# A change to a kernel

A Trainium2 kernel in Tile for eight cores. Each change is traced through the code before it is run; then its result is given, and at the end why.

## The inputs

From the reference program:

~~~python
kernel_name = 'mk_adaln_d2_jaxref_r8_fe2360'
~~~

The reference program's inputs, by name, type and shape, before any split over the cores:

~~~text
L0_attn_x: bfloat16 [8, 512, 128]
L0_attn_w_qkv: bfloat16 [384, 128]
L0_attn_w_proj: bfloat16 [128, 128]
L0_attn_b_proj: bfloat16 [128]
L0_ffn_gamma: bfloat16 [128]
L0_ffn_beta: bfloat16 [128]
L0_ffn_Wg: bfloat16 [8, 128]
L0_ffn_W1: bfloat16 [8, 128, 512]
L0_ffn_b1: bfloat16 [8, 512]
L0_ffn_W2: bfloat16 [8, 512, 128]
L0_ffn_b2: bfloat16 [8, 128]
L0_c: bfloat16 [8, 128]
L0_wmod: bfloat16 [128, 768]
L1_attn_Wq: bfloat16 [128, 128]
L1_attn_bq: bfloat16 [128]
L1_attn_Wk: bfloat16 [128, 128]
L1_attn_bk: bfloat16 [128]
L1_attn_Wv: bfloat16 [128, 1024]
L1_attn_bv: bfloat16 [1024]
L1_attn_gamma: bfloat16 [128]
L1_attn_beta: bfloat16 [128]
L1_ffn_gate_w: bfloat16 [8, 128]
L1_ffn_expert_w: bfloat16 [8, 128, 128]
L1_c: bfloat16 [8, 128]
L1_wmod: bfloat16 [128, 768]
~~~

## The kernel

This version passes the check below.

~~~python
import contextlib
import concourse.tile as tile
from concourse import mybir
import concourse.bass as bass
F32 = mybir.dt.float32
BF = mybir.dt.bfloat16
U32 = mybir.dt.uint32
I32 = mybir.dt.int32
A = mybir.AluOpType
AF = mybir.ActivationFunctionType
ET = mybir.EngineType
X = mybir.AxisListType.X
R8 = ("core_a", "core_b", "hbm")
NoSync = mybir.DependencyInfo(mybir.DependencyClass.NoSync, mybir.DependencyReason.DATA)
def input_shard_spec():
    return {
        "L0_attn_x": (R8, None, None),
        "L0_c": (R8, None),
        "L1_c": (R8, None),
    }
def kernel(tc, ins, outs):
    nc = tc.nc
    V, S, G, T, Y = nc.vector, nc.scalar, nc.gpsimd, nc.tensor, nc.sync
    with contextlib.ExitStack() as st:
        sp = st.enter_context(tc.sbuf_pool(name="sb", bufs=1))
        def sb(shape, dt, name):
            return sp.tile(shape, dt, name=name)
        def after(first, then):
            tc.add_manual_dep(then.ins, first.ins.name, NoSync, reason="order")
        S.preload_act_table_set("natural_log_exp_and_others")
        xt = sb([128, 4, 128], BF, "xt")
        cc_ = sb([128, 2], BF, "cc_")
        wmod = sb([128, 2, 768], BF, "wmod")
        wqkv = sb([128, 3, 128], BF, "wqkv")
        wpr = sb([128, 128], BF, "wpr")
        W1 = sb([128, 8, 512], BF, "W1")
        W2 = sb([128, 8, 4, 128], BF, "W2")
        rows = sb([8, 2, 128], BF, "rows")
        b1r = sb([1, 4096], BF, "b1r")
        b2r = sb([8, 128], BF, "b2r")
        colb = sb([128, 6], BF, "colb")
        bvc = sb([128, 8], BF, "bvc")
        wq = sb([128, 3, 128], BF, "wq")
        wv = sb([128, 1024], BF, "wv")
        ew = sb([128, 8, 128], BF, "ew")
        def col(i, n):
            G.dma_start(out=colb[:, i:i + 1], in_=ins[n].rearrange("(d a) -> d a", a=1))
        Y.dma_start(out=cc_[:, 0:1], in_=ins["L0_c"].rearrange("a d -> d a"))
        S.dma_start(out=xt[:], in_=ins["L0_attn_x"][0].rearrange("(c p) d -> p c d", p=128))
        Y.dma_start(out=wmod[:, 0, :], in_=ins["L0_wmod"][:, :])
        Y.dma_start(out=wqkv[:], in_=ins["L0_attn_w_qkv"].rearrange("(j p) d -> p j d", p=128))
        S.dma_start(out=wpr[:], in_=ins["L0_attn_w_proj"][:, :])
        Y.dma_start(out=b1r[:], in_=ins["L0_ffn_b1"].rearrange("(a e) f -> a (e f)", a=1))
        S.dma_start(out=W1[:, 0:4], in_=ins["L0_ffn_W1"][0:4].rearrange("e d f -> d e f"))
        Y.dma_start(out=rows[:, 0, :], in_=ins["L0_ffn_Wg"][:, :])
        Y.dma_start(out=b2r[:], in_=ins["L0_ffn_b2"][:, :])
        S.dma_start(out=W1[:, 4:8], in_=ins["L0_ffn_W1"][4:8].rearrange("e d f -> d e f"))
        Y.dma_start(out=cc_[:, 1:2], in_=ins["L1_c"].rearrange("a d -> d a"))
        Y.dma_start(out=wmod[:, 1, :], in_=ins["L1_wmod"][:, :])
        Y.dma_start(out=W2[:, 0:4], in_=ins["L0_ffn_W2"][0:4].rearrange("e (k p) d -> p e k d", p=128))
        Y.dma_start(out=wv[:], in_=ins["L1_attn_Wv"][:, :])
        Y.dma_start(out=W2[:, 4:8], in_=ins["L0_ffn_W2"][4:8].rearrange("e (k p) d -> p e k d", p=128))
        Y.dma_start(out=wq[:, 0, :], in_=ins["L1_attn_Wq"][:, :])
        Y.dma_start(out=wq[:, 1, :], in_=ins["L1_attn_Wk"][:, :])
        Y.dma_start(out=ew[:], in_=ins["L1_ffn_expert_w"].rearrange("e f h -> f e h"))
        Y.dma_start(out=rows[:, 1, :], in_=ins["L1_ffn_gate_w"][:, :])
        ident = sb([128, 128], BF, "ident")
        V.memset(ident[:], 0.0)
        G.affine_select(out=ident[:], in_=ident[:], pattern=[[-1, 128]], compare_op=A.not_equal, fill=1.0, base=0, channel_multiplier=1)
        for i, n in enumerate(["L0_ffn_gamma", "L0_ffn_beta"]):
            col(i, n)
        mask = sb([128, 128], BF, "mask")
        V.memset(mask[:], 1.0)
        mk3 = mask[:].rearrange("p (b e) -> p b e", e=8)
        G.affine_select(out=mk3, in_=mk3, pattern=[[-8, 16], [0, 8]], compare_op=A.is_ge, fill=0.0, base=0, channel_multiplier=1)
        G.affine_select(out=mk3, in_=mk3, pattern=[[8, 16], [0, 8]], compare_op=A.is_ge, fill=0.0, base=7, channel_multiplier=-1)
        col(4, "L0_attn_b_proj")
        e127 = sb([128, 1], F32, "e127")
        V.memset(e127[:], 0.0)
        G.affine_select(out=e127[:], in_=e127[:], pattern=[[0, 1]], compare_op=A.not_equal, fill=1.0, base=-127, channel_multiplier=1)
        eps = sb([128, 2], F32, "eps")
        V.memset(eps[:, 0:1], 1e-5)
        V.memset(eps[:, 1:2], 1e-6)
        mhalf = sb([128, 2], F32, "mhalf")
        V.memset(mhalf[:], -0.5)
        L127 = sb([128, 128], BF, "L127")
        V.memset(L127[:], 0.0)
        V.memset(L127[:, 127:128], 1.0)
        onesb = sb([128, 128], BF, "onesb")
        V.memset(onesb[:], 1.0)
        iota8 = sb([128, 8], U32, "iota8")
        G.iota(iota8[:], pattern=[[1, 8]], base=0, channel_multiplier=0)
        ph = st.enter_context(contextlib.ExitStack())
        pp = ph.enter_context(tc.psum_pool(name="ps", bufs=1))
        def psb(dt=F32):
            return pp.tile([128, 512], dt, name="b1", tag="b1", bufs=2)
        silh = sb([128, 2, 2], BF, "silh")
        mod = [sb([128, 6], F32, "mod%d" % l) for l in range(2)]
        modp = [sb([128, 2], F32, "modp%d" % l) for l in range(2)]
        gg = [sb([128, 2], F32, "gg%d" % l) for l in range(2)]
        rbb = [sb([128, 2, 128], F32, "rbb%d" % l) for l in range(2)]
        rbg = [sb([128, 128], F32, "rbg%d" % l) for l in range(2)]
        def mod_layer(l):
            sc = sb([128, 2], F32, "sc%d" % l)
            V.tensor_scalar_max(sc[:, 0:1], cc_[:, l:l + 1], -80.0)
            S.activation(out=sc[:, 1:2], in_=sc[:, 0:1], func=AF.Exp, scale=-1.0)
            sd = sb([128, 2], F32, "sd%d" % l)
            V.tensor_scalar_add(sd[:, 0:1], sc[:, 1:2], 1.0)
            V.reciprocal(out=sd[:, 1:2], in_=sd[:, 0:1])
            sil = sb([128, 1], F32, "sil%d" % l)
            V.tensor_tensor(out=sil[:], in0=sd[:, 1:2], in1=cc_[:, l:l + 1], op=A.mult)
            V.tensor_copy(out=silh[:, l, 0:1], in_=sil[:])
            V.tensor_tensor(out=silh[:, l, 1:2], in0=sil[:], in1=silh[:, l, 0:1], op=A.subtract)
            mp = pp.tile([128, 6, 2], F32, name="mp", tag="b1", bufs=2)
            for j in range(6):
                T.matmul(mp[:, j, :], lhsT=wmod[:, l, j * 128:(j + 1) * 128], rhs=silh[:, l, :], start=True, stop=True)
            V.tensor_reduce(out=mod[l][:], in_=mp[:], axis=X, op=A.add)
            V.tensor_scalar_add(modp[l][:], mod[l][:, 1::3], 1.0)
            sg = sb([128, 2], F32, "sg%d" % l)
            V.tensor_scalar(out=sg[:], in0=mod[l][:, 2::3], scalar1=0.0, scalar2=2.0, op0=A.is_ge, op1=A.mult)
            mg = sb([128, 2], F32, "mg%d" % l)
            V.scalar_tensor_tensor(out=mg[:], in0=mod[l][:, 2::3], scalar=-1.0, in1=mod[l][:, 2::3], op0=A.mult, op1=A.max)
            V.tensor_scalar_max(mg[:], mg[:], 0.25)
            V.scalar_tensor_tensor(out=gg[l][:], in0=sg[:], scalar=-1.0, in1=mg[:], op0=A.add, op1=A.mult)
        def mod_rows(l):
            mb = sb([128, 3], BF, "mb%d" % l)
            c0 = 4 - 3 * l
            V.tensor_copy(out=mb[:, 0:1], in_=mod[l][:, c0:c0 + 1])
            V.tensor_copy(out=mb[:, 1:2], in_=mod[l][:, c0 - 1:c0])
            V.tensor_copy(out=mb[:, 2:3], in_=gg[l][:, 1 - l:2 - l])
            pr = psb()
            for i in range(3):
                T.matmul(pr[:, i * 128:(i + 1) * 128], lhsT=mb[:, i:i + 1].to_broadcast([128, 128]), rhs=ident[:], start=True, stop=True)
            V.tensor_scalar_add(rbb[l][:, 0, :], pr[:, 0:128], 1.0)
            S.copy(out=rbb[l][:, 1, :], in_=pr[:, 128:256])
            S.copy(out=rbg[l][:], in_=pr[:, 256:384])
        def stats(src, cs, nm):
            n = len(cs)
            s6 = sb([128, n, 6], F32, nm + "s")
            mv = sb([128, n, 2], F32, nm + "m")
            for i, c in enumerate(cs):
                V.bn_stats(out=s6[:, i, :], in_=src(c))
            for i, c in enumerate(cs):
                V.bn_aggr(out=mv[:, i, :], in_=s6[:, i, :])
            return mv
        def rstd(mv, n, nm, pool=False):
            r = sb([128, n], F32, nm + "r")
            v = sb([128, n], F32, nm + "v")
            if pool:
                G.tensor_scalar(out=v[:], in0=mv[:, :, 1], scalar1=1e-5, scalar2=None, op0=A.add)
                G.tensor_tensor(out=r[:], in0=v[:], in1=mhalf[:, 0:n], op=A.pow)
            else:
                S.activation(out=v[:], in_=mv[:, :, 1], func=AF.Ln, bias=eps[:, 0:1])
                S.activation(out=r[:], in_=v[:], func=AF.Exp, scale=-0.5)
            return r
        mod_layer(0)
        mv = stats(lambda c: xt[:, c, :], range(4), "l0")
        r = rstd(mv, 4, "l0")
        xh = sb([128, 4, 128], BF, "xh")
        for c in range(4):
            mv_last = V.tensor_scalar(out=xh[:, c, :], in0=xt[:, c, :], scalar1=mv[:, c, 0:1], scalar2=r[:, c:c + 1], op0=A.subtract, op1=A.mult)
        wT = sb([128, 3, 128], BF, "wT")
        pw = psb(BF)
        for j in range(3):
            T.transpose(out=pw[:, j * 128:(j + 1) * 128], in_=wqkv[:, j, :], identity=ident[:])
        V.tensor_copy(out=wT[:].rearrange("p a b -> p (a b)"), in_=pw[:, 0:384])
        hT = sb([128, 512], BF, "hT")
        pt = psb(BF)
        for c in range(4):
            T.transpose(out=pt[:, c * 128:(c + 1) * 128], in_=xh[:, c, :], identity=ident[:])
        V.tensor_scalar(out=hT[:], in0=pt[:], scalar1=modp[0][:, 0:1], scalar2=mod[0][:, 0:1], op0=A.mult, op1=A.add)
        def elu1(ps, name):
            e = sb([128, 512], BF, name + "e")
            S.activation(out=e[:], in_=ps[:], func=AF.Relu, scale=-1.0)
            e2 = sb([128, 512], BF, name + "e2")
            S.activation(out=e2[:], in_=e[:], func=AF.Exp, scale=-1.0)
            q = sb([128, 512], BF, name + "r")
            V.tensor_scalar_max(q[:], ps[:], 0.0)
            o = sb([128, 512], BF, name)
            V.tensor_tensor(out=o[:], in0=q[:], in1=e2[:], op=A.add)
            return o
        pk = pp.tile([128, 1024], F32, name="pk", tag="up", bufs=2)
        for c in range(4):
            T.matmul(pk[:, c * 128:(c + 1) * 128], lhsT=hT[:, c * 128:(c + 1) * 128], rhs=wT[:, 1, :], start=True, stop=True)
        for c in range(4):
            T.matmul(pk[:, 512 + c * 128:512 + (c + 1) * 128], lhsT=hT[:, c * 128:(c + 1) * 128], rhs=wT[:, 2, :], start=True, stop=True)
        pq = pp.tile([128, 1024], F32, name="pq", tag="up", bufs=2)
        T.matmul(pq[:, 0:512], lhsT=wT[:, 0, :], rhs=hT[:], start=True, stop=True)
        kf = elu1(pk[:, 0:512], "kf")
        va = sb([128, 4, 129], BF, "va")
        V.memset(va[:, :, 128:129], 1.0)
        S.copy(out=va[:, :, 0:128], in_=pk[:, 512:1024].rearrange("p (c d) -> p c d", c=4))
        pkv = psb()
        for c in range(4):
            T.matmul(pkv[:, 0:129], lhsT=kf[:, c * 128:(c + 1) * 128], rhs=va[:, c, :], start=(c == 0), stop=(c == 3))
        qf = elu1(pq[:, 0:512], "qf")
        kvs = sb([128, 2, 128], BF, "kvs")
        ks = sb([128, 1], F32, "ks")
        V.tensor_copy(out=ks[:], in_=pkv[:, 128:129])
        V.tensor_scalar(out=kvs[:, 1, :], in0=mask[:], scalar1=ks[:], scalar2=None, op0=A.mult)
        V.tensor_tensor(out=kvs[:, 0, :], in0=pkv[:, 0:128], in1=mask[:], op=A.mult)
        mod_rows(0)
        wps = sb([128, 128], BF, "wps")
        V.tensor_scalar(out=wps[:], in0=wpr[:], scalar1=gg[0][:, 0:1], scalar2=None, op0=A.mult)
        pwp = psb(BF)
        T.transpose(out=pwp[:, 0:128], in_=wps[:], identity=ident[:])
        wpT = sb([128, 128], BF, "wpT")
        S.copy(out=wpT[:], in_=pwp[:, 0:128])
        bpd = sb([128, 128], BF, "bpd")
        bpc = sb([128, 1], F32, "bpc")
        V.tensor_tensor(out=bpc[:], in0=gg[0][:, 0:1], in1=colb[:, 4:5], op=A.mult)
        V.tensor_scalar(out=bpd[:], in0=ident[:], scalar1=bpc[:], scalar2=None, op0=A.mult)
        pnd = pp.tile([128, 1024], F32, name="pnd", tag="up", bufs=2)
        x1 = sb([128, 4, 128], F32, "x1")
        z1 = sb([128, 512], F32, "z1")
        z = sb([128, 512], F32, "z")
        oT = sb([128, 512], BF, "oT")
        T.matmul(pnd[:, 512:1024], lhsT=kvs[:, 1, :], rhs=qf[:], start=True, stop=True)
        T.matmul(pnd[:, 0:512], lhsT=kvs[:, 0, :], rhs=qf[:], start=True, stop=True)
        for hf in range(2):
            sl = slice(hf * 256, hf * 256 + 256)
            S.activation(out=z1[:, sl], in_=pnd[:, 512 + hf * 256:768 + hf * 256], func=AF.Ln, bias=eps[:, 1:2])
            S.activation(out=z[:, sl], in_=z1[:, sl], func=AF.Exp, scale=-1.0)
            V.tensor_tensor(out=oT[:, sl], in0=pnd[:, sl], in1=z[:, sl], op=A.mult)
            px = psb()
            for i in range(2):
                c = 2 * hf + i
                T.matmul(px[:, i * 128:(i + 1) * 128], lhsT=onesb[:], rhs=bpd[:], start=True, stop=False)
                T.matmul(px[:, i * 128:(i + 1) * 128], lhsT=oT[:, c * 128:(c + 1) * 128], rhs=wpT[:], start=False, stop=True)
            V.tensor_tensor(out=x1[:, 2 * hf:2 * hf + 2, :], in0=px[:, 0:256].rearrange("p (c d) -> p c d", c=2), in1=xt[:, 2 * hf:2 * hf + 2, :], op=A.add)
        M0_first = []
        def fold_matrix(i, nm):
            gc = sb([128, 2], F32, nm + "g")
            first = V.tensor_copy(out=gc[:, 0:1], in_=colb[:, i:i + 1])
            V.tensor_tensor(out=gc[:, 1:2], in0=gc[:, 0:1], in1=e127[:], op=A.mult)
            m = sb([128, 128], BF, nm)
            V.tensor_scalar(out=m[:], in0=ident[:], scalar1=gc[:, 0:1], scalar2=gc[:, 1:2], op0=A.mult, op1=A.subtract)
            V.tensor_copy(out=m[:, 127:128], in_=colb[:, i + 1:i + 2])
            M0_first.append(first)
            return m
        M0 = fold_matrix(0, "M0")
        after(mv_last, M0_first[0])
        W1f = sb([128, 8, 512], BF, "W1f")
        for e in range(8):
            p = pp.tile([128, 512], F32, name="pf", tag="y", bufs=2)
            T.matmul(p[:], lhsT=M0[:], rhs=W1[:, e, :], start=True, stop=False)
            T.matmul(p[:], lhsT=L127[0:1, :], rhs=b1r[:, e * 512:(e + 1) * 512], start=False, stop=True)
            S.copy(out=W1f[:, e, :], in_=p[:])
        def adaln(xv, l, cs, nm, h, n, pool):
            k = len(cs)
            mv = stats(xv, cs, nm + "a")
            r = rstd(mv, k, nm + "a", pool)
            t1 = sb([128, k, 128], F32, nm + "t")
            for i, c in enumerate(cs):
                V.scalar_tensor_tensor(out=t1[:, i, :], in0=xv(c), scalar=mv[:, i, 0:1], in1=rbb[l][:, 0, :], op0=A.subtract, op1=A.mult)
            for i, c in enumerate(cs):
                V.scalar_tensor_tensor(out=h[:, c, :], in0=t1[:, i, :], scalar=r[:, i:i + 1], in1=rbb[l][:, 1, :], op0=A.mult, op1=A.add)
            mv = stats(lambda c: h[:, c, :], cs, nm + "b")
            r = rstd(mv, k, nm + "b", pool)
            for i, c in enumerate(cs):
                V.tensor_scalar(out=n[:, c, 0:127], in0=h[:, c, 0:127], scalar1=mv[:, i, 0:1], scalar2=r[:, i:i + 1], op0=A.subtract, op1=A.mult)
        def toT(dst, src, cs):
            p = psb(BF)
            for i, c in enumerate(cs):
                T.transpose(out=p[:, i * 128:(i + 1) * 128], in_=src[:, c, :], identity=ident[:])
            V.tensor_copy(out=dst[:, cs[0] * 128:(cs[-1] + 1) * 128], in_=p[:, 0:128 * len(cs)])
        n0 = sb([128, 4, 128], BF, "n0")
        V.memset(n0[:, :, 127:128], 1.0)
        n1 = sb([128, 4, 128], BF, "n1")
        V.memset(n1[:, :, 127:128], 1.0)
        h0 = sb([128, 4, 128], F32, "h0")
        h1 = sb([128, 4, 128], F32, "h1")
        xnT = sb([128, 512], BF, "xnT")
        nT = sb([128, 512], BF, "nT")
        def gate_T(i, dst, m=None):
            p = psb(BF)
            T.transpose(out=p[:, 0:8], in_=rows[:, i, :], identity=ident[0:8, 0:8])
            if m is None:
                V.tensor_copy(out=dst[:], in_=p[:, 0:8])
                return
            t = sb([128, 8], BF, "gateT%d" % i)
            V.tensor_copy(out=t[:], in_=p[:, 0:8])
            p2 = psb()
            T.matmul(p2[:, 0:8], lhsT=m[:], rhs=t[:], start=True, stop=True)
            V.tensor_copy(out=dst[:], in_=p2[:, 0:8])
        x1v = lambda c: x1[:, c, :]
        adaln(x1v, 0, (0, 1), "f0", h0, n0, False)
        toT(xnT, n0, (0, 1))
        adaln(x1v, 0, (2, 3), "f1", h0, n0, False)
        toT(xnT, n0, (2, 3))
        WgT = sb([128, 8], BF, "WgT")
        gate_T(0, WgT, M0)
        pl = pp.tile([128, 4, 8], F32, name="pl", tag="b1", bufs=2)
        for c in range(4):
            T.matmul(pl[:, c, :], lhsT=xnT[:, c * 128:(c + 1) * 128], rhs=WgT[:], start=True, stop=True)
        lg = sb([128, 4, 8], F32, "lg")
        V.tensor_copy(out=lg[:], in_=pl[:])
        m8 = sb([128, 4, 8], F32, "m8")
        i8 = sb([128, 4, 8], U32, "i8")
        for c in range(4):
            V.max(out=m8[:, c, :], in_=lg[:, c, :])
        m8d = sb([128, 4, 8], F32, "m8d")
        V.tensor_tensor(out=m8d[:], in0=m8[:], in1=m8[:, :, 0:1].to_broadcast([128, 4, 8]), op=A.subtract)
        th = sb([128, 4, 8], F32, "th")
        S.activation(out=th[:], in_=m8d[:], func=AF.Tanh, scale=0.5)
        for c in range(4):
            V.max_index(out=i8[:, c, :], in_max=m8[:, c, :], in_values=lg[:, c, :])
        oh1 = sb([128, 4, 8], F32, "oh1")
        oh2 = sb([128, 4, 8], F32, "oh2")
        iob = iota8[:].unsqueeze(1).to_broadcast([128, 4, 8])
        V.tensor_tensor(out=oh1[:], in0=iob, in1=i8[:, :, 0:1].to_broadcast([128, 4, 8]), op=A.is_equal)
        V.tensor_tensor(out=oh2[:], in0=iob, in1=i8[:, :, 1:2].to_broadcast([128, 4, 8]), op=A.is_equal)
        td = sb([128, 4, 8], F32, "td")
        V.tensor_scalar(out=td[:], in0=th[:], scalar1=-1.0, scalar2=1.0, op0=A.mult, op1=A.add)
        V.reciprocal(out=td[:], in_=td[:])
        ex = sb([128, 4, 8], F32, "ex")
        V.scalar_tensor_tensor(out=ex[:], in0=th[:], scalar=1.0, in1=td[:], op0=A.add, op1=A.mult)
        zz = sb([128, 4], F32, "zz")
        V.tensor_reduce(out=zz[:], in_=ex[:], axis=X, op=A.add)
        dn = sb([128, 4], F32, "dn")
        V.tensor_tensor(out=dn[:], in0=ex[:, :, 0], in1=ex[:, :, 1], op=A.add)
        V.scalar_tensor_tensor(out=dn[:], in0=zz[:], scalar=1e-9, in1=dn[:], op0=A.mult, op1=A.add)
        V.reciprocal(out=dn[:], in_=dn[:])
        g12 = sb([128, 4, 2], F32, "g12")
        V.tensor_tensor(out=g12[:], in0=ex[:, :, 0:2], in1=dn[:].unsqueeze(2).to_broadcast([128, 4, 2]), op=A.mult)
        gts = sb([128, 4, 8], F32, "gts")
        ga1 = sb([128, 4, 8], F32, "ga1")
        ga2 = sb([128, 4, 8], F32, "ga2")
        V.tensor_tensor(out=ga1[:], in0=oh1[:], in1=g12[:, :, 0:1].to_broadcast([128, 4, 8]), op=A.mult)
        V.tensor_tensor(out=ga2[:], in0=oh2[:], in1=g12[:, :, 1:2].to_broadcast([128, 4, 8]), op=A.mult)
        V.tensor_tensor(out=gts[:], in0=ga1[:], in1=ga2[:], op=A.add)
        gtb = sb([128, 4, 8], BF, "gtb")
        V.tensor_copy(out=gtb[:], in_=gts[:])
        acc = [sb([128, 128], F32, "acc%d" % c) for c in range(4)]
        hg = sb([128, 4, 128], F32, "hg")
        def scaleW2(e):
            G.tensor_tensor(out=W2[:, e], in0=W2[:, e], in1=rbg[0][:].unsqueeze(1).to_broadcast([128, 4, 128]), op=A.mult)
        scaleW2(0)
        scaleW2(1)
        for a in (0, 2):
            G.tensor_tensor(out=hg[:, a:a + 2, :], in0=h0[:, a:a + 2, :], in1=rbg[0][:].unsqueeze(1).to_broadcast([128, 2, 128]), op=A.mult)
            for c in (a, a + 1):
                G.tensor_tensor(out=acc[c][:], in0=hg[:, c, :], in1=x1[:, c, :], op=A.add)
            if a == 0:
                for e in range(2, 8):
                    scaleW2(e)
        b2s = sb([8, 128], BF, "b2s")
        V.tensor_tensor(out=b2s[:], in0=b2r[:], in1=rbg[0][0:8, :], op=A.mult)
        gT = sb([8, 512], BF, "gT")
        hp = ph.enter_context(tc.sbuf_pool(name="hid", bufs=3))
        hid = {}
        gelus = []
        def up(k, e):
            t = hp.tile([128, 8, 128], BF, name="hidt")
            p = pp.tile([128, 8, 128], F32, name="pu", tag="up", bufs=2)
            if k == 0:
                for q in range(4):
                    T.matmul(p[:, 2 * q:2 * q + 2, :].rearrange("p a b -> p (a b)"), lhsT=W1f[:, e, q * 128:(q + 1) * 128], rhs=xnT[:, 0:256], start=True, stop=True)
            else:
                for q in range(8):
                    T.matmul(p[:, q, :], lhsT=W1f[:, 2 * e + q // 4, (q % 4) * 128:(q % 4) * 128 + 128], rhs=xnT[:, (k + 1) * 128:(k + 2) * 128], start=True, stop=True)
            gelus.append(S.activation(out=t[:], in_=p[:], func=AF.Gelu_apprx_tanh))
            hid[k, e] = t
        def down(k, e):
            t = hid[k, e]
            p = pp.tile([128, 2, 128], F32, name="py", tag="y", bufs=2)
            for i in range(2):
                for q in range(4):
                    if k == 0:
                        T.matmul(p[:, i, :], lhsT=t[:, 2 * q + i, :], rhs=W2[:, e, q, :], start=(q == 0), stop=(q == 3))
                    else:
                        T.matmul(p[:, i, :], lhsT=t[:, 4 * i + q, :], rhs=W2[:, 2 * e + i, q, :], start=(q == 0), stop=(q == 3))
            for i in range(2):
                c, x = (i, e) if k == 0 else (k + 1, 2 * e + i)
                V.scalar_tensor_tensor(out=acc[c][:], in0=p[:, i, :], scalar=gts[:, c, x:x + 1], in1=acc[c][:], op0=A.mult, op1=A.add)
        def b2_add(hf):
            pg = psb(BF)
            for i in range(2):
                T.transpose(out=pg[0:8, i * 128:(i + 1) * 128], in_=gtb[:, 2 * hf + i, :], identity=ident[:])
            V.tensor_copy(out=gT[:, hf * 256:hf * 256 + 256], in_=pg[0:8, 0:256])
            pb = psb()
            for i in range(2):
                c = 2 * hf + i
                T.matmul(pb[:, i * 128:(i + 1) * 128], lhsT=gT[:, c * 128:(c + 1) * 128], rhs=b2s[:], start=True, stop=True)
                V.tensor_tensor(out=acc[c][:], in0=pb[:, i * 128:(i + 1) * 128], in1=acc[c][:], op=A.add)
        up(0, 0)
        for e in range(1, 8):
            up(0, e)
            down(0, e - 1)
            if e == 3:
                b2_add(0)
            if e == 5:
                b2_add(1)
        mod_layer(1)
        mod_rows(1)
        for i, n in ((2, "L1_attn_gamma"), (3, "L1_attn_beta"), (5, "L1_attn_bq")):
            col(i, n)
        M1 = fold_matrix(2, "M1")
        G.dma_start(out=bvc[:], in_=ins["L1_attn_bv"].rearrange("(d k) -> d k", k=8))
        w4 = sb([128, 128, 4], F32, "w4")
        wv3 = wv[:].rearrange("p (a b) -> p a b", b=8)
        G.tensor_tensor(out=w4[:], in0=wv3[:, :, 0:4], in1=wv3[:, :, 4:8], op=A.add)
        w2_ = sb([128, 128, 2], F32, "w2_")
        G.tensor_tensor(out=w2_[:], in0=w4[:, :, 0:2], in1=w4[:, :, 2:4], op=A.add)
        G.tensor_tensor(out=wq[:, 2, :], in0=w2_[:, :, 0], in1=w2_[:, :, 1], op=A.add)
        bvs = sb([128, 1], F32, "bvs")
        V.tensor_reduce(out=bvs[:], in_=bvc[:], axis=X, op=A.add)
        bqf = sb([128, 1], F32, "bqf")
        V.tensor_copy(out=bqf[:], in_=colb[:, 5:6])
        bd = sb([128, 3, 128], BF, "bd")
        V.tensor_scalar(out=bd[:, 0, :], in0=ident[:], scalar1=bqf[:], scalar2=None, op0=A.mult)
        V.memset(bd[:, 1, :], 0.0)
        V.tensor_scalar(out=bd[:, 2, :], in0=ident[:], scalar1=bvs[:], scalar2=None, op0=A.mult)
        pwq = psb()
        T.matmul(pwq[:, 0:384], lhsT=M1[:], rhs=wq[:].rearrange("p a b -> p (a b)"), start=True, stop=False)
        T.matmul(pwq[:, 0:384], lhsT=L127[:], rhs=bd[:].rearrange("p a b -> p (a b)"), start=False, stop=True)
        wqp = sb([128, 2, 8, 32], BF, "wqp")
        V.memset(wqp[:], 0.0)
        G.affine_select(out=wqp[:, 1, :, 16:17], in_=wqp[:, 1, :, 16:17], pattern=[[0, 8], [0, 1]], compare_op=A.not_equal, fill=1.0, base=-127, channel_multiplier=1)
        V.tensor_scalar(out=wqp[:, :, :, 0:16], in0=pwq[:, 0:256].rearrange("p (w h k) -> p w h k", w=2, h=8), scalar1=0.5, scalar2=None, op0=A.mult)
        wvf = sb([128, 128], BF, "wvf")
        S.copy(out=wvf[:], in_=pwq[:, 256:384])
        ews = sb([128, 8, 128], BF, "ews")
        V.tensor_scalar(out=ews[:], in0=ew[:], scalar1=gg[1][:, 1:2], scalar2=None, op0=A.mult)
        dgb = sb([128, 128], F32, "dgb")
        V.tensor_scalar(out=dgb[:], in0=ident[:], scalar1=gg[1][:, 1:2], scalar2=None, op0=A.mult)
        ewT = sb([128, 8, 128], BF, "ewT")
        for hh in range(2):
            p = psb(BF)
            for e in range(4):
                T.transpose(out=p[:, e * 128:(e + 1) * 128], in_=ews[:, hh * 4 + e, :], identity=ident[:])
            V.tensor_tensor(out=ewT[:, hh * 4:hh * 4 + 4, :], in0=p[:].rearrange("p (a b) -> p a b", a=4), in1=dgb[:].unsqueeze(1).to_broadcast([128, 4, 128]), op=A.add)
        M1b = sb([128, 128], BF, "M1b")
        mbe = sb([128, 1], F32, "mbe")
        V.tensor_tensor(out=mbe[:], in0=modp[1][:, 1:2], in1=e127[:], op=A.mult)
        V.tensor_scalar(out=M1b[:], in0=ident[:], scalar1=modp[1][:, 1:2], scalar2=mbe[:], op0=A.mult, op1=A.subtract)
        V.tensor_copy(out=M1b[:, 127:128], in_=mod[1][:, 3:4])
        ewf = sb([128, 8, 128], BF, "ewf")
        for hh in range(2):
            p = psb()
            T.matmul(p[:], lhsT=M1b[:], rhs=ewT[:, hh * 4:hh * 4 + 4, :].rearrange("p a b -> p (a b)"), start=True, stop=True)
            V.tensor_copy(out=ewf[:, hh * 4:hh * 4 + 4, :].rearrange("p a b -> p (a b)"), in_=p[:])
        gwT = sb([128, 8], BF, "gwT")
        gate_T(1, gwT, M1b)
        hsel = sb([128, 2, 8], BF, "hsel")
        V.memset(hsel[:], 1.0)
        G.affine_select(out=hsel[:], in_=hsel[:], pattern=[[128, 2], [-32, 8]], compare_op=A.is_ge, fill=0.0, base=0, channel_multiplier=1)
        G.affine_select(out=hsel[:], in_=hsel[:], pattern=[[-128, 2], [32, 8]], compare_op=A.is_ge, fill=0.0, base=15, channel_multiplier=-1)
        rowm = sb([128, 4], F32, "rowm")
        V.memset(rowm[:], 0.0)
        G.affine_select(out=rowm[:], in_=rowm[:], pattern=[[-32, 4]], compare_op=A.not_equal, fill=1.0, base=-16, channel_multiplier=1)
        rowc = sb([128, 1], F32, "rowc")
        V.tensor_reduce(out=rowc[:], in_=rowm[:], axis=X, op=A.add)
        PIECES = ((0, 1), (2,), (3,))
        BOUND = 40.0
        qq = sb([128, 2, 512], BF, "qq")
        kk = sb([128, 2, 512], BF, "kk")
        sqr = sb([128, 4, 512], BF, "sqr")
        vp = sb([128, 4, 8, 17], BF, "vp")
        V.memset(vp[:, :, :, 16:17], 1.0)
        qsh = sb([128, 1], F32, "qsh")
        ind = sb([128, 34], BF, "ind")
        V.memset(ind[:], 0.0)
        def qkv(k):
            cs = PIECES[k]
            n = 128 * len(cs)
            lo = 128 * cs[0]
            sl = slice(lo, lo + n)
            pqk = {}
            for w in (1, 0):
                p = psb()
                for g in range(2):
                    T.matmul(p[:, g * n:(g + 1) * n], lhsT=wqp[:, w, 4 * g:4 * g + 4, :].rearrange("p a b -> p (a b)"), rhs=nT[:, sl], start=True, stop=True)
                pqk[w] = p
                if w == 1:
                    V.tensor_copy(out=kk[:, :, sl], in_=p[:, 0:2 * n].rearrange("p (g s) -> p g s", g=2))
                elif k > 0:
                    shifted_q(k, p)
                S.activation(out=sqr[:, 2 * w:2 * w + 2, sl], in_=p[:, 0:2 * n].rearrange("p (g s) -> p g s", g=2), func=AF.Square)
            if k == 0:
                pn = pp.tile([8, 2, 256], F32, name="pn", tag="y", bufs=2)
                for w in range(2):
                    for g in range(2):
                        T.matmul(pn[:, w, :], lhsT=hsel[:, g, :], rhs=sqr[:, 2 * w + g, sl], start=(g == 0), stop=(g == 1))
                shift(pn)
                shifted_q(0, pqk[0])
            else:
                pn = pp.tile([128, 2, 8], F32, name="pn", tag="y", bufs=2)
                for w in range(2):
                    for g in range(2):
                        T.matmul(pn[:, w, :], lhsT=sqr[:, 2 * w + g, sl], rhs=hsel[:, g, :], start=(g == 0), stop=(g == 1))
                V.tensor_scalar(out=ind[:, 16 * k - 14:16 * k + 2], in0=pn[:].rearrange("p a b -> p (a b)"), scalar1=BOUND, scalar2=None, op0=A.is_gt)
            pv = psb()
            for i, c in enumerate(cs):
                T.matmul(pv[:, i * 128:(i + 1) * 128], lhsT=nT[:, c * 128:(c + 1) * 128], rhs=wvf[:], start=True, stop=True)
            S.copy(out=vp[:, cs[0]:cs[-1] + 1, :, 0:16], in_=pv[:, 0:n].rearrange("p (c h k) -> p c h k", c=len(cs), h=8))
        def shifted_q(k, p):
            lo, m = 16 * PIECES[k][0], 16 * len(PIECES[k])
            V.tensor_scalar(out=qq[:].rearrange("p g (b a) -> p g b a", b=8)[:, :, :, lo:lo + m], in0=p[:, 0:16 * m].rearrange("p (g a b) -> p g b a", g=2, b=8), scalar1=qsh[:], scalar2=None, op0=A.add)
        def shift(pn):
            nrm = sb([8, 2], F32, "nrm")
            V.tensor_reduce(out=nrm[:], in_=pn[:], axis=X, op=A.max)
            V.tensor_scalar(out=ind[0:8, 0:2], in0=nrm[:], scalar1=BOUND, scalar2=None, op0=A.is_gt)
            nb = sb([8, 1], BF, "nb")
            V.tensor_scalar(out=nb[:], in0=nrm[:, 0:1], scalar1=nrm[:, 1:2], scalar2=0.51, op0=A.add, op1=A.mult)
            pb = psb()
            T.matmul(pb[:, 0:8], lhsT=nb[:].to_broadcast([8, 128]), rhs=ident[0:8, 0:8], start=True, stop=True)
            ngm = sb([128, 1], F32, "ngm")
            V.tensor_reduce(out=ngm[:], in_=pb[:, 0:8], axis=X, op=A.max, negate=True)
            V.tensor_tensor(out=qsh[:], in0=ngm[:], in1=rowc[:], op=A.mult)
        x2v = lambda c: acc[c][:]
        up(1, 0)
        down(0, 7)
        up(1, 1)
        down(1, 0)
        adaln(x2v, 1, PIECES[0], "g0", h1, n1, True)
        up(1, 2)
        down(1, 1)
        up(1, 3)
        down(1, 2)
        toT(nT, n1, PIECES[0])
        up(2, 0)
        down(1, 3)
        up(2, 1)
        down(2, 0)
        adaln(x2v, 1, PIECES[1], "g1", h1, n1, True)
        qkv(0)
        up(2, 2)
        down(2, 1)
        up(2, 3)
        down(2, 2)
        tl = S.preload_act_table_set("natural_log_exp_and_others")
        after(gelus[-1], tl)
        down(2, 3)
        adaln(x2v, 1, PIECES[2], "g2", h1, n1, False)
        toT(nT, n1, PIECES[1])
        qkv(1)
        toT(nT, n1, PIECES[2])
        qkv(2)
        res = [sb([128, 128], BF, "res%d" % c) for c in range(4)]
        every = [sb([128, 8, 128], BF, "every%d" % c) for c in range(4)]
        P = [sb([128, 2, 4, 8, 64], BF, "P%d" % c) for c in range(4)]
        x3n = [sb([128, 128], BF, "x3n%d" % c) for c in range(4)]
        for c in range(4):
            V.memset(x3n[c][:, 127:128], 1.0)
        prp = ph.enter_context(tc.sbuf_pool(name="pr", bufs=2))
        def probs(c, ts, lo, hi):
            g = c // 2
            n = hi - lo
            ps = pp.tile([128, 2, 512], F32, name="sc", tag="up", bufs=2)
            for k, t in enumerate(ts):
                for i in range(2):
                    j = 32 * ((2 * c + i) % 4)
                    T.matmul(ps[:, i, k * 8 * n:(k + 1) * 8 * n], lhsT=kk[j:j + 32, g, t * 128:(t + 1) * 128], rhs=qq[j:j + 32, g, :].rearrange("p (b a) -> p b a", b=8)[:, :, lo:hi], start=True, stop=True, tile_position=(j, 0))
            src = ps[:, :, 0:len(ts) * 8 * n].rearrange("p i (b a) -> p i b a", a=n)
            dst = P[c][:, :, ts[0]:ts[-1] + 1].rearrange("p i t b a -> p i (t b) a")[:, :, :, lo:hi]
            return S.activation(out=dst, in_=src, func=AF.Exp)
        def first_probs():
            return [probs(c, (0, 1), 0, 32) for c in range(4)]
        after(tl, first_probs()[0])
        pfl = psb()
        T.matmul(pfl[0:1, 0:34], lhsT=onesb[:, 0:1], rhs=ind[:], start=True, stop=True)
        fl = sb([1, 1], I32, "fl")
        V.tensor_reduce(out=fl[:], in_=pfl[0:1, 0:34], axis=X, op=A.max)
        rv = nc.values_load(fl[:], engines=[ET.PE, ET.DVE, ET.Activation], min_val=0, max_val=128)
        with tc.If(rv != 0):
            for g in range(2):
                for b in range(4):
                    bs = slice(b * 128, b * 128 + 128)
                    mp4 = prp.tile([128, 4, 32], BF, name="mp4")
                    V.memset(mp4[:], 0.0)
                    for jj in range(2):
                        ps = pp.tile([128, 2, 512], F32, name="scm", tag="up", bufs=2)
                        for i in range(2):
                            j = 32 * (2 * jj + i)
                            T.matmul(ps[:, i, :], lhsT=qq[j:j + 32, g, bs], rhs=kk[j:j + 32, g, :], start=True, stop=True, tile_position=(j, 0))
                        V.tensor_reduce(out=mp4[:, 2 * jj:2 * jj + 2, 16:17].rearrange("p a b -> p (a b)"), in_=ps[:], axis=X, op=A.max, negate=True)
                    pm = psb()
                    T.matmul(pm[:, 0:128], lhsT=mp4[:].rearrange("p a b -> p (a b)"), rhs=ident[:], start=True, stop=True)
                    V.tensor_tensor(out=qq[:, g, bs], in0=pm[:, 0:128], in1=qq[:, g, bs], op=A.add)
            first_probs()
        for c in range(4):
            probs(c, (0, 1), 32, 48)
            probs(c, (2,), 0, 48)
            probs(c, (0, 1, 2), 48, 64)
            probs(c, (3,), 0, 64)
            po = pp.tile([128, 8, 17], F32, name="po", tag="b1", bufs=2)
            for t in range(4):
                for sr in range(8):
                    for i in range(2):
                        T.matmul(po[64 * i:64 * i + 64, sr, :], lhsT=P[c][:, i, t, sr, :], rhs=vp[:, t, 2 * c + i, :], start=(t == 0 and sr == 0), stop=(t == 3 and sr == 7), skip_group_check=True, tile_position=(0, 64 * i))
            rc = prp.tile([128, 8], F32, name="rc")
            V.reciprocal(out=rc[:], in_=po[:, :, 16])
            at = prp.tile([128, 128], F32, name="at")
            V.tensor_tensor(out=at[:].rearrange("p (a b) -> p a b", a=8), in0=po[:, :, 0:16], in1=rc[:].unsqueeze(2).to_broadcast([128, 8, 16]), op=A.mult)
            ag = prp.tile([128, 128], F32, name="ag")
            (G if c < 3 else V).tensor_tensor(out=ag[:], in0=at[:], in1=rbg[1][:], op=A.mult)
            x3 = prp.tile([128, 128], F32, name="x3")
            V.tensor_tensor(out=x3[:], in0=ag[:], in1=acc[c][:], op=A.add)
            mv = stats(lambda c: x3[:], (c,), "o%d" % c)
            r = rstd(mv, 1, "o%d" % c)
            V.tensor_scalar(out=x3n[c][:, 0:127], in0=x3[:, 0:127], scalar1=mv[:, 0, 0:1], scalar2=r[:], op0=A.subtract, op1=A.mult)
            pT = psb(BF)
            T.transpose(out=pT[:, 0:128], in_=x3n[c][:], identity=ident[:])
            xT = prp.tile([128, 128], BF, name="xT")
            V.tensor_copy(out=xT[:], in_=pT[:, 0:128])
            pgt = psb()
            T.matmul(pgt[:, 0:8], lhsT=xT[:], rhs=gwT[:], start=True, stop=True)
            py = []
            for i in range(2):
                pyi = pp.tile([128, 512], F32, name="py", tag="y", bufs=2)
                T.matmul(pyi[:], lhsT=xT[:], rhs=ewf[:, 4 * i:4 * i + 4, :].rearrange("p a b -> p (a b)"), start=True, stop=True)
                py.append(pyi)
            gs = prp.tile([128, 8], F32, name="gs")
            V.tensor_copy(out=gs[:], in_=pgt[:, 0:8])
            gm = prp.tile([128, 8], F32, name="gm")
            V.max(out=gm[:], in_=gs[:])
            gi = prp.tile([128, 8], U32, name="gi")
            V.max_index(out=gi[:], in_max=gm[:], in_values=gs[:])
            oh = prp.tile([128, 8], F32, name="oh")
            V.tensor_tensor(out=oh[:], in0=iota8[:], in1=gi[:, 0:1].to_broadcast([128, 8]), op=A.is_equal)
            ch = [prp.tile([128, 128], F32, name="ch%d" % i) for i in range(2)]
            for e in range(8):
                yv = py[e // 4][:, (e % 4) * 128:(e % 4) * 128 + 128]
                i = e % 2
                if e == 1:
                    V.tensor_scalar(out=ch[1][:], in0=yv, scalar1=oh[:, e:e + 1], scalar2=None, op0=A.mult)
                else:
                    V.scalar_tensor_tensor(out=ch[i][:], in0=yv, scalar=oh[:, e:e + 1], in1=x3[:] if e == 0 else ch[i][:], op0=A.mult, op1=A.add)
            V.tensor_tensor(out=res[c][:], in0=ch[0][:], in1=ch[1][:], op=A.add)
        with tc.collective(replica_groups=[list(range(8))], shared_outs=[e[:] for e in every], sems=4) as cc:
            for c in range(4):
                cc.remote_dma_broadcast_einops(every[c][:], res[c][:], remote_sem=cc.sems[c], repeat="R p f -> S p R f")
                cc.wait_inc(cc.sems[c], 16, acquire=[every[c][:]])
                Y.dma_start(out=outs[0][:, c * 128:(c + 1) * 128, :].rearrange("r p d -> p r d"), in_=every[c][:])
~~~

## The check

Each version is built for the chip and then run in the instruction-level simulator with its race detector on. The run must end, and the outputs must be finite and agree with the reference within bounds. A version can fail by a data race, a semaphore race, a deadlock, NaN or inf, wrong values, a read of memory that it has not written, or a refusal by the build. The simulator fills memory that was never written with NaN and refuses most reads of bytes that still belong to an earlier tile. Tile gives a tile its slot at its first write; tiles of one tag take their slots in the order in which the code first writes them, while other ready work may be reordered; a deadlock over slots is found when the kernel is built.

## Change 1, to the kernel above

~~~diff
--- before.py
+++ after.py
@@ -36,7 +36,8 @@
         W1 = sb([128, 8, 512], BF, "W1")
         W2 = sb([128, 8, 4, 128], BF, "W2")
         rows = sb([8, 2, 128], BF, "rows")
-        b1r = sb([1, 4096], BF, "b1r")
+        b1r = sb([128, 4096], BF, "b1r")
+        V.memset(b1r[:], 0.0)
         b2r = sb([8, 128], BF, "b2r")
         colb = sb([128, 6], BF, "colb")
         bvc = sb([128, 8], BF, "bvc")
@@ -50,7 +51,7 @@
         Y.dma_start(out=wmod[:, 0, :], in_=ins["L0_wmod"][:, :])
         Y.dma_start(out=wqkv[:], in_=ins["L0_attn_w_qkv"].rearrange("(j p) d -> p j d", p=128))
         S.dma_start(out=wpr[:], in_=ins["L0_attn_w_proj"][:, :])
-        Y.dma_start(out=b1r[:], in_=ins["L0_ffn_b1"].rearrange("(a e) f -> a (e f)", a=1))
+        Y.dma_start(out=b1r[0:1, :], in_=ins["L0_ffn_b1"].rearrange("(a e) f -> a (e f)", a=1))
         S.dma_start(out=W1[:, 0:4], in_=ins["L0_ffn_W1"][0:4].rearrange("e d f -> d e f"))
         Y.dma_start(out=rows[:, 0, :], in_=ins["L0_ffn_Wg"][:, :])
         Y.dma_start(out=b2r[:], in_=ins["L0_ffn_b2"][:, :])
@@ -102,7 +103,9 @@
         rbg = [sb([128, 128], F32, "rbg%d" % l) for l in range(2)]
         def mod_layer(l):
             sc = sb([128, 2], F32, "sc%d" % l)
-            V.tensor_scalar_max(sc[:, 0:1], cc_[:, l:l + 1], -80.0)
+            sc_i = V.tensor_scalar_max(sc[:, 0:1], cc_[:, l:l + 1], -80.0)
+            if l == 1:
+                after(x1_i[1], sc_i)
             S.activation(out=sc[:, 1:2], in_=sc[:, 0:1], func=AF.Exp, scale=-1.0)
             sd = sb([128, 2], F32, "sd%d" % l)
             V.tensor_scalar_add(sd[:, 0:1], sc[:, 1:2], 1.0)
@@ -143,6 +146,7 @@
             for i, c in enumerate(cs):
                 V.bn_aggr(out=mv[:, i, :], in_=s6[:, i, :])
             return mv
+        rst_i = []
         def rstd(mv, n, nm, pool=False):
             r = sb([128, n], F32, nm + "r")
             v = sb([128, n], F32, nm + "v")
@@ -151,7 +155,7 @@
                 G.tensor_tensor(out=r[:], in0=v[:], in1=mhalf[:, 0:n], op=A.pow)
             else:
                 S.activation(out=v[:], in_=mv[:, :, 1], func=AF.Ln, bias=eps[:, 0:1])
-                S.activation(out=r[:], in_=v[:], func=AF.Exp, scale=-0.5)
+                rst_i.append(S.activation(out=r[:], in_=v[:], func=AF.Exp, scale=-0.5))
             return r
         mod_layer(0)
         mv = stats(lambda c: xt[:, c, :], range(4), "l0")
@@ -168,7 +172,7 @@
         pt = psb(BF)
         for c in range(4):
             T.transpose(out=pt[:, c * 128:(c + 1) * 128], in_=xh[:, c, :], identity=ident[:])
-        V.tensor_scalar(out=hT[:], in0=pt[:], scalar1=modp[0][:, 0:1], scalar2=mod[0][:, 0:1], op0=A.mult, op1=A.add)
+        hT_i = V.tensor_scalar(out=hT[:], in0=pt[:], scalar1=modp[0][:, 0:1], scalar2=mod[0][:, 0:1], op0=A.mult, op1=A.add)
         def elu1(ps, name):
             e = sb([128, 512], BF, name + "e")
             S.activation(out=e[:], in_=ps[:], func=AF.Relu, scale=-1.0)
@@ -210,24 +214,25 @@
         bpc = sb([128, 1], F32, "bpc")
         V.tensor_tensor(out=bpc[:], in0=gg[0][:, 0:1], in1=colb[:, 4:5], op=A.mult)
         V.tensor_scalar(out=bpd[:], in0=ident[:], scalar1=bpc[:], scalar2=None, op0=A.mult)
-        pnd = pp.tile([128, 1024], F32, name="pnd", tag="up", bufs=2)
+        pden = pp.tile([128, 1024], F32, name="pden", tag="up", bufs=2)
+        pnum = pp.tile([128, 1024], F32, name="pnum", tag="up", bufs=2)
         x1 = sb([128, 4, 128], F32, "x1")
         z1 = sb([128, 512], F32, "z1")
-        z = sb([128, 512], F32, "z")
-        oT = sb([128, 512], BF, "oT")
-        T.matmul(pnd[:, 512:1024], lhsT=kvs[:, 1, :], rhs=qf[:], start=True, stop=True)
-        T.matmul(pnd[:, 0:512], lhsT=kvs[:, 0, :], rhs=qf[:], start=True, stop=True)
+        zh = [sb([128, 256], F32, "z%d" % i) for i in range(2)]
+        oT = [sb([128, 256], BF, "oT%d" % i) for i in range(2)]
+        T.matmul(pden[:, 0:512], lhsT=kvs[:, 1, :], rhs=qf[:], start=True, stop=True)
         for hf in range(2):
-            sl = slice(hf * 256, hf * 256 + 256)
-            S.activation(out=z1[:, sl], in_=pnd[:, 512 + hf * 256:768 + hf * 256], func=AF.Ln, bias=eps[:, 1:2])
-            S.activation(out=z[:, sl], in_=z1[:, sl], func=AF.Exp, scale=-1.0)
-            V.tensor_tensor(out=oT[:, sl], in0=pnd[:, sl], in1=z[:, sl], op=A.mult)
+            T.matmul(pnum[:, hf * 512:hf * 512 + 256], lhsT=kvs[:, 0, :], rhs=qf[:, hf * 256:hf * 256 + 256], start=True, stop=True)
+        S.activation(out=z1[:], in_=pden[:, 0:512], func=AF.Ln, bias=eps[:, 1:2])
+        x1_i = []
+        for hf in range(2):
+            S.activation(out=zh[hf][:], in_=z1[:, hf * 256:hf * 256 + 256], func=AF.Exp, scale=-1.0)
+            V.tensor_tensor(out=oT[hf][:], in0=pnum[:, hf * 512:hf * 512 + 256], in1=zh[hf][:], op=A.mult)
             px = psb()
             for i in range(2):
-                c = 2 * hf + i
                 T.matmul(px[:, i * 128:(i + 1) * 128], lhsT=onesb[:], rhs=bpd[:], start=True, stop=False)
-                T.matmul(px[:, i * 128:(i + 1) * 128], lhsT=oT[:, c * 128:(c + 1) * 128], rhs=wpT[:], start=False, stop=True)
-            V.tensor_tensor(out=x1[:, 2 * hf:2 * hf + 2, :], in0=px[:, 0:256].rearrange("p (c d) -> p c d", c=2), in1=xt[:, 2 * hf:2 * hf + 2, :], op=A.add)
+                T.matmul(px[:, i * 128:(i + 1) * 128], lhsT=oT[hf][:, i * 128:(i + 1) * 128], rhs=wpT[:], start=False, stop=True)
+            x1_i.append(V.tensor_tensor(out=x1[:, 2 * hf:2 * hf + 2, :], in0=px[:, 0:256].rearrange("p (c d) -> p c d", c=2), in1=xt[:, 2 * hf:2 * hf + 2, :], op=A.add))
         M0_first = []
         def fold_matrix(i, nm):
             gc = sb([128, 2], F32, nm + "g")
@@ -239,12 +244,12 @@
             M0_first.append(first)
             return m
         M0 = fold_matrix(0, "M0")
-        after(mv_last, M0_first[0])
+        after(hT_i, M0_first[0])
         W1f = sb([128, 8, 512], BF, "W1f")
         for e in range(8):
             p = pp.tile([128, 512], F32, name="pf", tag="y", bufs=2)
             T.matmul(p[:], lhsT=M0[:], rhs=W1[:, e, :], start=True, stop=False)
-            T.matmul(p[:], lhsT=L127[0:1, :], rhs=b1r[:, e * 512:(e + 1) * 512], start=False, stop=True)
+            T.matmul(p[:], lhsT=L127[:], rhs=b1r[:, e * 512:(e + 1) * 512], start=False, stop=True)
             S.copy(out=W1f[:, e, :], in_=p[:])
         def adaln(xv, l, cs, nm, h, n, pool):
             k = len(cs)
@@ -350,6 +355,7 @@
         hp = ph.enter_context(tc.sbuf_pool(name="hid", bufs=3))
         hid = {}
         gelus = []
+        last_rstd = rst_i[-1]
         def up(k, e):
             t = hp.tile([128, 8, 128], BF, name="hidt")
             p = pp.tile([128, 8, 128], F32, name="pu", tag="up", bufs=2)
@@ -360,6 +366,8 @@
                 for q in range(8):
                     T.matmul(p[:, q, :], lhsT=W1f[:, 2 * e + q // 4, (q % 4) * 128:(q % 4) * 128 + 128], rhs=xnT[:, (k + 1) * 128:(k + 2) * 128], start=True, stop=True)
             gelus.append(S.activation(out=t[:], in_=p[:], func=AF.Gelu_apprx_tanh))
+            if len(gelus) == 1:
+                after(last_rstd, gelus[0])
             hid[k, e] = t
         def down(k, e):
             t = hid[k, e]
@@ -396,6 +404,7 @@
         for i, n in ((2, "L1_attn_gamma"), (3, "L1_attn_beta"), (5, "L1_attn_bq")):
             col(i, n)
         M1 = fold_matrix(2, "M1")
+        after(x1_i[1], M0_first[1])
         G.dma_start(out=bvc[:], in_=ins["L1_attn_bv"].rearrange("(d k) -> d k", k=8))
         w4 = sb([128, 128, 4], F32, "w4")
         wv3 = wv[:].rearrange("p (a b) -> p a b", b=8)
@@ -404,9 +413,11 @@
         G.tensor_tensor(out=w2_[:], in0=w4[:, :, 0:2], in1=w4[:, :, 2:4], op=A.add)
         G.tensor_tensor(out=wq[:, 2, :], in0=w2_[:, :, 0], in1=w2_[:, :, 1], op=A.add)
         bvs = sb([128, 1], F32, "bvs")
-        V.tensor_reduce(out=bvs[:], in_=bvc[:], axis=X, op=A.add)
+        bvs_i = V.tensor_reduce(out=bvs[:], in_=bvc[:], axis=X, op=A.add)
         bqf = sb([128, 1], F32, "bqf")
-        V.tensor_copy(out=bqf[:], in_=colb[:, 5:6])
+        after(x1_i[1], bvs_i)
+        bqf_i = V.tensor_copy(out=bqf[:], in_=colb[:, 5:6])
+        after(x1_i[1], bqf_i)
         bd = sb([128, 3, 128], BF, "bd")
         V.tensor_scalar(out=bd[:, 0, :], in0=ident[:], scalar1=bqf[:], scalar2=None, op0=A.mult)
         V.memset(bd[:, 1, :], 0.0)
~~~

### Trace

1. The hunks, in the diff's order.
- `b1r` grows from `[1, 4096]` to `[128, 4096]` BF and gets `V.memset(b1r[:], 0.0)`. Its DMA now targets `b1r[0:1, :]`.
- `mod_layer` keeps `sc_i` and, for l == 1, orders it behind `x1_i[1]`.
- `rst_i` collects the ScalarE Exp of each non-pool `rstd`.
- `hT_i` is the handle of the instruction that writes `hT`.
- `pnd` becomes `pden` and `pnum`, both tag "up", bufs=2. `z` becomes two `zh` tiles named `"z%d" % i`, and `oT` becomes two tiles named `"oT%d" % i`. There is one Ln over 512 columns, and `x1_i` is collected.
- `M0_first[0]` is ordered behind `hT_i` instead of `mv_last`. The bias matmul uses `L127[:]` and all 128 rows of `b1r`.
- `last_rstd = rst_i[-1]` is taken, and the first gelu is ordered behind it.
- `M0_first[1]`, `bvs_i` and `bqf_i` are ordered behind `x1_i[1]`.

2. `b1r`. `V.memset(b1r[:], 0.0)` writes 128 rows, then the DMA writes row 0. Could the memset land after the DMA? Both are accesses to one tile, and the write-after-write is tracked from the order in the code, so the DMA waits. The Trainium skill (SBUF) gives partitions as dim 0, and a one-row tile already used those bytes on every partition in the allocator, so 8192 bytes per partition were spent before too. Space does not move.

3. The bias matmul: `T.matmul(p[:], lhsT=L127[:], rhs=b1r[:, e * 512:(e + 1) * 512], start=False, stop=True)`. K is now 128. `L127` is 0 except column 127, which is 1 in every row. Output row 127 receives the sum over k of `b1r[k, :]`, that is row 0 plus 127 zeros. Other output rows receive 0. For e = 0 the columns are 0:512, for e = 4 they are 2048:2560, for e = 7 they are 3584:4096. The value is the same as with `L127[0:1, :]`, and every row has a writer.

4. `mod_layer` and `x1_i`. `mod_layer(0)` runs before `x1_i` exists; is the name read? `if l == 1:` shields it. When `mod_layer(1)` is called, after the loop over `up(0, e)`, the list has two entries, and index 1 exists. `x1_i[1]` is a VectorE add and `sc_i` is on VectorE, so a NoSync edge on one queue. `x1` for hf = 1 reads `px` and `xt`, neither of which comes from `mod_layer(1)`, so there is no cycle. The same holds for `M0_first[1]`, `bvs_i` and `bqf_i`: VectorE, later in the code, not ancestors of `x1`.

5. `after(hT_i, M0_first[0])`. `hT_i` needs `pt`, `modp[0]` and `mod[0]`. `M0` is used only by the fold of W1 and by `gate_T(0, ...)`, both later. No cycle.

6. `last_rstd`. At that line the list holds the Exps of l0, f0a, f0b, f1a, f1b, so index -1 is f1b. The first gelu reads `pu` made from `xnT[:, 0:256]` and `W1f`. The f1b Exp needs `h0` chunks 2 and 3, which come from `x1` and `rbb[0]`. Nothing there waits on a gelu or on an "up" slot held by `up(0, 0)`. Both are on ScalarE. Acyclic.

7. PSUM tag "up". First writes come in the order `pk`, `pq`, `pden`, `pnum`, `pu`. `pden` takes the slot of `pk`, read by `kf`'s Relu and max and by the copy into `va`. `pnum` takes the slot of `pq`, read by `qf`'s Relu and max, and both matmuls need `qf` anyway. The banks stay at 2 for b1, 2 × 2 for up, 2 for y, that is 8. `pnum` writes columns 0:256 (first bank) and 512:768 (second bank), each with `start=True` in its own bank. The reads use `pnum[:, hf * 512:hf * 512 + 256]`, the same columns. `pden[:, 0:512]` is fully written before the Ln. Nothing unwritten is read.

8. `oT`. For hf = 0, chunk i = 0 reads `oT[0][:, 0:128]`, global columns 0:128; for hf = 1, i = 1 reads `oT[1][:, 128:256]`, global columns 384:512. This matches the old `c * 128` slices. The names "oT0" and "oT1" occur nowhere else in the `sb` pool ("o0s", "o0m" differ).

9. The `zh` tiles. The lines are `z1 = sb([128, 512], F32, "z1")` and `zh = [sb([128, 256], F32, "z%d" % i) for i in range(2)]`. The list yields the names "z0" and "z1". Is the second "z1" a separate tile in memory?
- `sb` is `return sp.tile(shape, dt, name=name)`, with no tag and a pool of bufs=1. Tiles of one tag share the slots; with no tag the name serves as the tag.
- Could the tag be something other than the name? If it came from the variable in `sb`, every tile of the pool would share one slot, which the passing code excludes. `hp.tile([128, 8, 128], BF, name="hidt")` with bufs=3 and `prp.tile(..., name="rc")` with bufs=2 rotate by exactly this repeated name.
- So the 512-column `z1` and `zh[1]` are two tiles of tag "z1" sharing one slot.

10. The order over that slot. The first write of tag "z1" is `S.activation(out=z1[:], in_=pden[:, 0:512], func=AF.Ln, ...)`, which takes the slot. For hf = 0, `S.activation(out=zh[0][:], in_=z1[:, 0:256], ...)` writes "z0" and reads `z1`; fine. For hf = 1, `S.activation(out=zh[1][:], in_=z1[:, 256:512], func=AF.Exp, scale=-1.0)` is the first write of `zh[1]`. It needs the slot, which is free only once the release of the old `z1` has run. That release depends on every accessor of `z1`, and this same instruction is one of them. The Exp waits on a release that waits on the Exp. No reordering helps, because the only slot is held by its own input.

11. Are other names doubled? "z0", "zz", "sc0", "sd0", "M0g" and "mg0" are each unique; the old "z" is gone. Only "z1" repeats.

12. Weighing. The other hunks hold: the bias sum, the new edges, the split PSUM tiles. The fault met on every schedule is the slot cycle on "z1", found while the kernel is built, before any simulated value. The one uncertainty is that the default tag for a named tile is inferred from how the other pools behave. The forecast is a deadlock over the slot of tag "z1".

Verdict before the run: it deadlocks (chance of passing: 5 in 100).

### Result

The version deadlocked.

~~~text
concourse.bass_interp.DeadlockException: Deadlock detected!
Tile z1_299 (needed by I-314, InstActivation from kernel.py::229) is waiting for a slot of tag 'z1' (without tag= or offset=, a tile's tag is its name) of pool 'sb' (bufs=1); all of that tag's slots are held by z1_297.
Tile pu_518 (needed by I-519, InstMatmult from kernel.py::364) is waiting for a slot of tag 'up' of pool 'ps' (bufs=2); all of that tag's slots are held by pnum_295, pu_511.
If the tiles on a line above must be live at the same time, raise bufs= for their tag or give some of them another tag.
Core 0, ins I-315, InstTensorTensor from kernel.py::230 deadlocked waiting for instruction I-314, InstActivation from kernel.py::229 to complete in instruction I-315
Core 0, ins I-318, InstMatmult from kernel.py::234 deadlocked waiting for instruction I-315, InstTensorTensor from kernel.py::230 to complete in instruction I-318
Core 0, ins I-319, InstMatmult from kernel.py::233 deadlocked waiting for instruction I-318, InstMatmult from kernel.py::234 to start in instruction I-319
Core 0, ins I-320, InstMatmult from kernel.py::234 deadlocked waiting for instruction I-315, InstTensorTensor from kernel.py::230 to complete in instruction I-320
Core 0, ins I-320, InstMatmult from kernel.py::234 deadlocked waiting for instruction I-319, InstMatmult from kernel.py::233 to start in instruction I-320
Core 0, ins I-320, InstMatmult from kernel.py::234 deadlocked waiting for instruction I-318, InstMatmult from kernel.py::234 to start in instruction I-320
Core 0, ins I-321, InstTensorTensor from kernel.py::235 deadlocked waiting for instruction I-320, InstMatmult from kernel.py::234 to complete in instruction I-321
Core 0, ins I-321, InstTensorTensor from kernel.py::235 deadlocked waiting for instruction I-318, InstMatmult from kernel.py::234 to complete in instruction I-321
[cut]
~~~

## Trying a fix

Steps 9 and 10 found this fault: z1_299, needed by I-314, is `zh[1]`, and z1_297, the holder of the one slot of tag 'z1', is the 512-column `z1`, which I-314 itself reads. The repair gives the `zh` tiles names of their own.

~~~diff
--- before.py
+++ after.py
@@ -219,5 +219,5 @@
         x1 = sb([128, 4, 128], F32, "x1")
         z1 = sb([128, 512], F32, "z1")
-        zh = [sb([128, 256], F32, "z%d" % i) for i in range(2)]
+        zh = [sb([128, 256], F32, "zh%d" % i) for i in range(2)]
         oT = [sb([128, 256], BF, "oT%d" % i) for i in range(2)]
         T.matmul(pden[:, 0:512], lhsT=kvs[:, 1, :], rhs=qf[:], start=True, stop=True)
~~~

The names "zh0" and "zh1" occur nowhere else in pool 'sb', so the second Exp no longer waits for the slot of its own input. The separate slot adds 1024 bytes per partition beside the 2048 of `z1`, about what the old `z` took. The 'up' line, with pnum_295 and pu_511 as holders, should follow from the same stall, since `pnum` is read by I-315. The remaining risk is a race or a cycle among the new edges that this deadlock hid. Chance of passing: 88 in 100.

The patched version passed the check.

The run confirms that the separate names end the deadlock, and that the "up" line was a consequence; the patched version was not run on a chip. The patch cures the fault and gives up no part of the change. The forecast's "about what the old `z` took" is false of 1024 bytes: the old `z` took 2048 per partition, as "zh0" and "zh1" do together. No hunk was tested alone.

## Why change 1 failed

The deciding rule is in the message: without `tag=` or `offset=`, a tile's tag is its name. The helper `sb` passes only a name, and its pool has `bufs=1`, so a repeated name is a shared slot.

Before the change the two tiles were named "z1" and "z". Those are two tags, so the Exp that read one and wrote the other never waited for the slot of its own input.

On a chip. The build stops while the instructions are being ordered, so no program exists and nothing reaches a chip.

The trace in hindsight. Steps 9 and 10 decided it. Step 9 inferred that the name is the tag; the message confirms it, settling the doubt left in step 12.

The patched version keeps the bias matmul over 128 rows, the new ordering edges and the split `pden`/`pnum`, and it passed the check with them together, which agrees with steps 2 to 8. Step 11 holds as well: with every formatted name expanded, "z1" is the only one that the failing version repeats in `sb`.

To carry over. When a change adds or renames tiles in a `bufs=1` pool without tags, expand every formatted name and compare it with the names already used. Where the tiles pass no `bufs=` of their own, a repeat is a shared slot, and it deadlocks where a use of the old tile is the new tile's first write, as here, or must come after that write.
